# A change to a kernel

A Trainium2 kernel in Tile for eight cores. Each change is traced through the code before it is run; then its result is given, and at the end why.

## The reference

~~~python
import numpy as np
import jax
import jax.numpy as jnp
def _softmax(x, axis=-1):
    return jax.nn.softmax(x, axis=axis)
def _gelu(x):
    return jax.nn.gelu(x, approximate=True)
def _silu(x):
    return jax.nn.silu(x)
def _sigmoid(x):
    return jax.nn.sigmoid(x)
def _layernorm(x, axis=-1, eps=1e-05):
    m = jnp.mean(x, axis=axis, keepdims=True)
    v = jnp.var(x, axis=axis, keepdims=True)
    return (x - m) / jnp.sqrt(v + eps)
def _scatter_add(tgt, idx, src, axis=0):
    return tgt.at[idx].add(src)
def _segment_sum(src, seg, n):
    return jax.ops.segment_sum(src, seg, n)
kernel_name = 'mk_seq_postln_d1_jaxref_r4_20a0b9'
def setup_float32(seed: int=0):
    np.random.seed(seed)
    _w = jnp.asarray
    def _L0_attn_setup():
        import jax, jax.numpy as jnp
        import numpy as np
        HIDDEN = 512
        KEY = 512
        EPS = 1e-05
        key = jax.random.key(0)
        k1, k2, k3 = jax.random.split(key, 3)
        B, S = (4, 512)
        x = jax.random.normal(k1, (B, S, HIDDEN), dtype=jnp.float32)
        bq = 1.0 / np.sqrt(HIDDEN)
        qkv = jax.random.uniform(k2, (HIDDEN, KEY * 3), minval=-bq, maxval=bq, dtype=jnp.float32)
        bo = 1.0 / np.sqrt(KEY)
        o_proj = jax.random.uniform(k3, (KEY, HIDDEN), minval=-bo, maxval=bo, dtype=jnp.float32)
        gamma = jnp.ones((HIDDEN,), dtype=jnp.float32)
        beta = jnp.zeros((HIDDEN,), dtype=jnp.float32)
        return {'x': x, 'qkv': qkv, 'o_proj': o_proj, 'gamma': gamma, 'beta': beta}
    _L0_attn_in = _L0_attn_setup()
    def _L0_ffn_setup():
        import jax, jax.numpy as jnp
        import numpy as np
        TOP_K = 2
        key = jax.random.key(0)
        ks = jax.random.split(key, 5)
        B, S, D, INTER, E = (4, 512, 512, 512, 8)
        x = jax.random.normal(ks[0], (B, S, D), dtype=jnp.float32)
        w1 = jax.random.normal(ks[1], (INTER, D), dtype=jnp.float32) * (1.0 / np.sqrt(D))
        w3 = jax.random.normal(ks[2], (INTER, INTER), dtype=jnp.float32) * (1.0 / np.sqrt(INTER))
        w2 = jax.random.normal(ks[3], (D, INTER), dtype=jnp.float32) * (1.0 / np.sqrt(INTER))
        wr = jax.random.normal(ks[4], (E, D), dtype=jnp.float32) * (1.0 / np.sqrt(D))
        return {'x': x, 'w1': w1, 'w3': w3, 'w2': w2, 'wr': wr}
    _L0_ffn_in = _L0_ffn_setup()
    _d = {'L0_attn_x': _L0_attn_in['x'], 'L0_attn_qkv': _L0_attn_in['qkv'], 'L0_attn_o_proj': _L0_attn_in['o_proj'], 'L0_attn_gamma': _L0_attn_in['gamma'], 'L0_attn_beta': _L0_attn_in['beta'], 'L0_ffn_w1': _L0_ffn_in['w1'], 'L0_ffn_w3': _L0_ffn_in['w3'], 'L0_ffn_w2': _L0_ffn_in['w2'], 'L0_ffn_wr': _L0_ffn_in['wr']}
    _x0 = _d['L0_attn_x']
    _d['L0_attn_x'] = jax.random.normal(jax.random.fold_in(jax.random.key(0), 1), (4, 2048, 512), dtype=_x0.dtype)
    del _x0
    return _d
def reference_float32(L0_attn_x, L0_attn_qkv, L0_attn_o_proj, L0_attn_gamma, L0_attn_beta, L0_ffn_w1, L0_ffn_w3, L0_ffn_w2, L0_ffn_wr):
    def _L0_attn_ref(x, qkv, o_proj, gamma, beta):
        import jax, jax.numpy as jnp
        import numpy as np
        HIDDEN = 512
        KEY = 512
        EPS = 1e-05
        residual = x
        mu = jnp.mean(x, axis=-1, keepdims=True)
        var = jnp.mean((x - mu) ** 2, axis=-1, keepdims=True)
        x_norm = (x - mu) / jnp.sqrt(var + EPS) * gamma + beta
        q = x_norm @ qkv[:, :KEY]
        k = x_norm @ qkv[:, KEY:2 * KEY]
        v = x_norm @ qkv[:, 2 * KEY:]
        scale = 1.0 / jnp.sqrt(jnp.float32(KEY))
        scores = jnp.einsum('bsk,btk->bst', q, k) * scale
        S_len = x.shape[1]
        causal = jnp.tril(jnp.ones((S_len, S_len), dtype=bool))
        scores = jnp.where(causal[None], scores, -jnp.inf)
        attn = jax.nn.softmax(scores, axis=-1)
        out = attn @ v
        out = out @ o_proj
        return out + residual
    def _L0_ffn_ref(x, w1, w3, w2, wr):
        import jax, jax.numpy as jnp
        import numpy as np
        TOP_K = 2
        B, S, D = x.shape
        xr = x.reshape(-1, D)
        route_probs = jax.nn.softmax(xr @ wr.T, axis=-1)
        routes_k, indices_k = jax.lax.top_k(route_probs, TOP_K)
        gates = routes_k / jnp.sum(routes_k, axis=-1, keepdims=True)
        h = jax.nn.silu(xr @ w1.T)
        h = jax.nn.silu(h @ w3.T)
        h = h @ w2.T
        out = jnp.zeros_like(xr)
        for k in range(TOP_K):
            out = out.at[indices_k[:, k]].add(gates[:, k:k + 1] * h)
        return out.reshape(B, S, D)
    x = L0_attn_x
    x = _layernorm(x + _L0_attn_ref(x, L0_attn_qkv, L0_attn_o_proj, L0_attn_gamma, L0_attn_beta), axis=-1)
    x = _layernorm(x + _L0_ffn_ref(x, L0_ffn_w1, L0_ffn_w3, L0_ffn_w2, L0_ffn_wr), axis=-1)
    return x
_drawn_inputs = setup_float32
def setup_float32(seed=0):
    import zlib
    import numpy as np
    out = dict(_drawn_inputs(seed))
    spreads = {'L0_attn_gamma': (1.0, 0.6), 'L0_attn_beta': (0.0, 0.504)}
    factors = {'L0_attn_qkv': 3.067, 'L0_attn_o_proj': 2.912, 'L0_ffn_w1': 8.0, 'L0_ffn_wr': 8.0}
    for name, (base, spread) in spreads.items():
        noise = np.random.default_rng([zlib.crc32(name.encode()), seed]).standard_normal(out[name].shape)
        drawn = base * np.exp(spread * noise) if base else spread * noise
        out[name] = jnp.asarray(drawn.astype(out[name].dtype))
    for name, factor in factors.items():
        out[name] = (out[name] * factor).astype(out[name].dtype)
    return out
def setup_inputs():
    return {k: jnp.asarray(v).astype(jnp.bfloat16) for k, v in setup_float32(0).items()}
def reference(**inputs):
    out = reference_float32(**{k: v.astype(jnp.float32) for k, v in inputs.items()})
    return jax.tree.map(lambda v: v.astype(jnp.bfloat16), out)
~~~

## The kernel

This version passes the check below.

~~~python
import math
from contextlib import ExitStack
import numpy as np
import concourse.bass as bass
from concourse import masks, mybir
from concourse.libnrt import get_dma_mask_from_physical, logical_to_physical_core_id
F32 = mybir.dt.float32
BF16 = mybir.dt.bfloat16
ACT = mybir.ActivationFunctionType
ALU = mybir.AluOpType
AX = mybir.AxisListType
ENG = mybir.EngineType
P = 128
NS = 8
EPS = 1e-5
NEG = -1e30
CHIP = [list(range(8))]
def input_shard_spec():
    blk = ("hbm", ("core_a", "core_b"))
    return {
        "L0_attn_x": (("core_a", "core_b"), None, None),
        "L0_attn_o_proj": (None, "hbm"),
        "L0_ffn_w1": blk,
        "L0_ffn_w3": blk,
        "L0_ffn_w2": blk,
    }
def _mask_table():
    t = np.zeros((2, P, 4 * P), np.float32)
    s = np.arange(P)
    t[:, :, 2 * P:3 * P] = np.where(s[None, :] <= s[:, None], 0.0, NEG)
    t[0, :, 3 * P:] = NEG
    return t
def kernel(tc, ins, outs):
    nc = tc.nc
    out = outs[0]
    x = ins["L0_attn_x"]
    qkv, wo = ins["L0_attn_qkv"], ins["L0_attn_o_proj"]
    gam, bet = ins["L0_attn_gamma"], ins["L0_attn_beta"]
    w1, w3, w2, wr = (ins["L0_ffn_" + n] for n in ("w1", "w3", "w2", "wr"))
    isq = 1.0 / math.sqrt(512.0)
    table = nc.inline_tensor(_mask_table(), name="mask_table")
    with ExitStack() as st:
        const = st.enter_context(tc.sbuf_pool(name="const", bufs=1))
        wk = st.enter_context(tc.sbuf_pool(name="wk", bufs=2))
        sm = st.enter_context(tc.sbuf_pool(name="sm", bufs=8))
        wo_ = st.enter_context(tc.sbuf_pool(name="wo_", bufs=4))
        dr = st.enter_context(tc.tile_pool(name="dr", bufs=1, space=bass.MemoryType.DRAM))
        ps_s = st.enter_context(tc.psum_pool(name="ps_s", bufs=4))
        ps_t = st.enter_context(tc.psum_pool(name="ps_t", bufs=2))
        ps_m = st.enter_context(tc.psum_pool(name="ps_m", bufs=2))
        ident = const.tile([P, P], BF16, name="ident")
        masks.make_identity(nc, ident[:])
        pid_sp = nc.sync.partition_id()
        par_sp = pid_sp % 2
        pid_pool = nc.gpsimd.partition_id()
        nhalf = const.tile([P, 4], F32, name="nhalf")
        nc.gpsimd.memset(nhalf[:], -0.5)
        wqb = const.tile([P, 512], BF16, name="wqb")
        nc.sync.dma_start(wqb[:], qkv.rearrange("(k p) n -> k p n", p=P)[bass.ds(pid_sp // 2, 1), :, 0:512]
                            .rearrange("o p n -> p (o n)"))
        wkb = const.tile([P, 2, 512], BF16, name="wkb")
        nc.sync.dma_start(wkb[:], qkv.rearrange("(h b p) n -> h p b n", h=2, p=P)[bass.ds(par_sp, 1), :, :, 512:1024]
                          .rearrange("o p b n -> p (o b) n"))
        xs = const.tile([P, 16, 512], BF16, name="xs")
        xr = x[0].rearrange("(j two q) f -> two q j f", two=2, q=P)
        xd = xs[:].rearrange("p (j two) f -> p two j f", two=2)
        def xload(w, j0, n):
            sel = par_sp if w == 0 else 1 - par_sp
            nc.sync.dma_start(xd[:, w, j0:j0 + n, :],
                              xr[bass.ds(sel, 1), :, j0:j0 + n, :].rearrange("o q j f -> q (o j) f"))
        xload(0, 0, 1)
        xload(1, 0, 1)
        xload(0, 1, 1)
        xload(1, 1, 1)
        xload(0, 2, 1)
        xload(1, 2, 1)
        wvn = const.tile([P, 512], BF16, name="wvn")
        nc.gpsimd.dma_start(wvn[:], qkv.rearrange("(b p) n -> b p n", p=P)[bass.ds(pid_pool // 2, 1), :, 1024:1536]
                            .rearrange("o p n -> p (o n)"))
        g4 = const.tile([P, 4], BF16, name="g4")
        b4 = const.tile([P, 4], BF16, name="b4")
        nc.gpsimd.dma_start(g4[:], gam.rearrange("(b p) -> p b", p=P))
        nc.gpsimd.dma_start(b4[:], bet.rearrange("(b p) -> p b", p=P))
        mask = const.tile([P, 4 * P], BF16, name="mask")
        nc.gpsimd.dma_start(mask[:], table[bass.ds(pid_pool % 2, 1)].rearrange("o p f -> p (o f)"))
        won = const.tile([P, 4, 256], BF16, name="won")
        nc.sync.dma_start(won[:], wo.rearrange("(b p) n -> p b n", p=P))
        wn = const.tile([P, 3, 2, P], BF16, name="wn")
        for k, w in enumerate((w1, w3, w2)):
            nc.sync.dma_start(wn[:, k], w.rearrange("(b p) n -> p b n", p=P))
        wrs = const.tile([8, 512], BF16, name="wrs")
        iota8 = const.tile([P, 8], F32, name="iota8")
        nc.gpsimd.iota(iota8[:], [[1, 8]], base=0, channel_multiplier=0,
                       allow_small_or_imprecise_dtypes=True)
        frecv = const.tile([P, 8, 32], F32, name="frecv")
        gf = const.tile([P, 4], F32, name="gf")
        wqT = const.tile([P, 4, P], BF16, name="wqT")
        wkT = [const.tile([P, 2, 256], BF16, name="wkT%d" % i) for i in range(2)]
        msh = const.tile([P, 256], BF16, name="msh")
        mall = const.tile([P, 8, 256], BF16, name="mall")
        mm = const.tile([P, 4, 512], BF16, name="mm")
        csb = const.tile([P, 4], F32, name="csb")
        zs = const.tile([P, 16, 512], BF16, name="zs")
        zT = const.tile([P, 4, 2048], BF16, name="zT")
        yT = const.tile([P, 4, 1024], BF16, name="yT")
        wsh = const.tile([P, 4, 256], BF16, name="wsh")
        wall = const.tile([P, 8, 4, 256], BF16, name="wall")
        wvT = const.tile([P, 4, P], BF16, name="wvT")
        bbc = const.tile([P, 4, P], BF16, name="bbc")
        bo = const.tile([P, 512], F32, name="bo")
        xb = const.tile([P, NS, 512], F32, name="xb")
        x1 = const.tile([P, NS, 512], BF16, name="x1")
        x1T = const.tile([P, 4, NS * P], BF16, name="x1T")
        ot = const.tile([P, NS, 512], BF16, name="ot")
        wrT = const.tile([P, 4, 8], BF16, name="wrT")
        gate = const.tile([P, NS, 8], BF16, name="gate")
        lgs = const.tile([P, NS, 8], F32, name="lgs")
        h1 = const.tile([P, 4, NS * P], BF16, name="h1")
        recv = dr.tile([NS, 7, P, 512], BF16, name="recv")
        def wfull(k, b):
            return wall[:, 2 * b:2 * b + 2, k, :]
        def wcols(k, b, c):
            return wall[:, 2 * b + c // 2, k, (c % 2) * P:(c % 2 + 1) * P]
        def m_block(between):
            pt = ps_t.tile([P, 4, P], BF16, name="pt")
            for v in range(4):
                nc.tensor.transpose(pt[:, v, :], wqb[:, v * P:(v + 1) * P], ident[:])
            nc.vector.tensor_copy(wqT[:], pt[:])
            for h in range(2):
                pt = ps_s.tile([P, 2, 2, P], BF16, name="s")
                for v in range(2):
                    for b in range(2):
                        nc.tensor.transpose(pt[:, v, b, :], wkb[:, b, (2 * h + v) * P:(2 * h + v + 1) * P], ident[:])
                if h == 0:
                    nc.scalar.copy(wkT[h][:], pt[:].rearrange("p v b q -> p v (b q)"))
                else:
                    between()
                    nc.vector.tensor_copy(wkT[h][:], pt[:].rearrange("p v b q -> p v (b q)"))
            pm = ps_m.tile([P, 256], F32, name="pm")
            for v in range(4):
                nc.tensor.matmul(pm[:], lhsT=wqT[:, v, :], rhs=wkT[v // 2][:, v % 2, :], start=v == 0, stop=v == 3)
            nc.scalar.mul(msh[:], pm[:], isq)
        def fold_c():
            pc = ps_s.tile([P, 4], F32, name="s")
            for j in range(4):
                for i in range(4):
                    nc.tensor.matmul(pc[:, j:j + 1], lhsT=mall[:, 2 * i + j // 2, (j % 2) * P:(j % 2 + 1) * P],
                                     rhs=b4[:, i:i + 1], start=i == 0, stop=i == 3)
            nc.vector.tensor_tensor(csb[:], pc[:], gf[:], ALU.mult)
        def fold_m():
            for i in range(4):
                src = mall[:, 2 * i:2 * i + 2, :].rearrange("p h c -> p (h c)")
                nc.vector.tensor_scalar(mm[:, i, :], src, gf[:, i:i + 1], None, ALU.mult)
        def prep_blocks():
            pt = ps_t.tile([P, 4, P], BF16, name="pt")
            for v in range(4):
                nc.tensor.transpose(pt[:, v, :], wvn[:, v * P:(v + 1) * P], ident[:])
            nc.scalar.copy(wvT[:], pt[:])
            pt = ps_t.tile([P, 3, 2, P], BF16, name="pt")
            for k in range(3):
                for b in range(2):
                    nc.tensor.transpose(pt[:, k, b, :], wn[:, k, b, :], ident[:])
            nc.scalar.copy(wsh[:, 1:4, :], pt[:].rearrange("p k b q -> p k (b q)"))
        def prep_wvo():
            pw = ps_m.tile([P, 256], F32, name="pm")
            for v in range(4):
                nc.tensor.matmul(pw[:], lhsT=wvT[:, v, :], rhs=won[:, v, :], start=v == 0, stop=v == 3)
            nc.scalar.copy(wsh[:, 0, :], pw[:])
        mvs = {}
        def bn(mv, k, t):
            stt = sm.tile([P, 6], F32, name="stt")
            nc.vector.bn_stats(stt[:], xs[:, t, :])
            nc.vector.bn_aggr(mv[:, k, :], stt[:])
        def rsqrt(mv, n):
            rs = sm.tile([P, n], F32, name="rs")
            nc.gpsimd.tensor_scalar(rs[:], mv[:, :, 1], EPS, None, ALU.add)
            nc.gpsimd.tensor_tensor(rs[:], rs[:], nhalf[:, 0:n], ALU.pow)
            return rs
        def ln_stats(g):
            mv = sm.tile([P, 2, 2], F32, name="mv")
            for t in range(2):
                bn(mv, t, 2 * g + t)
            mvs[g] = (mv, rsqrt(mv, 2))
        def ln_z(g, eng=nc.vector):
            mv, rs = mvs[g]
            for t in range(2):
                eng.tensor_scalar(zs[:, 2 * g + t, :], xs[:, 2 * g + t, :], mv[:, t, 0:1], rs[:, t:t + 1],
                                        ALU.subtract, ALU.mult)
        def double(j):
            nc.gpsimd.tensor_scalar(xb[:, j, :], xs[:, 2 * j, :], 2.0, None, ALU.mult)
        def residual(j):
            nc.gpsimd.tensor_tensor(xb[:, j, :], xb[:, j, :], bo[:], ALU.add)
        def z_transpose(j, copy=nc.scalar.copy):
            pt = ps_t.tile([P, 4, 2, P], BF16, name="pt")
            for t in range(2):
                for b in range(4):
                    nc.tensor.transpose(pt[:, b, t, :], zs[:, 2 * j + t, b * P:(b + 1) * P], ident[:])
            copy(zT[:, :, j * 256:(j + 1) * 256], pt[:].rearrange("p b t q -> p b (t q)"))
        def yproj(j0, n):
            for jb in range(4):
                py = ps_s.tile([P, n * P], F32, name="s")
                for i in range(4):
                    rhs = zT[:, i, j0 * 256:(j0 + n) * 256].rearrange("p (j w q) -> p j w q", w=2, q=P)[:, :, 0, :]
                    nc.tensor.matmul(py[:], lhsT=mm[:, i, jb * P:(jb + 1) * P], rhs=rhs, start=i == 0, stop=i == 3)
                nc.scalar.activation(yT[:, jb, j0 * P:(j0 + n) * P], py[:], ACT.Identity,
                                     scale=gf[:, jb:jb + 1], bias=csb[:, jb:jb + 1])
        S = {}
        def scores(j, then=lambda: None):
            nk = (2 * j + 2) * P
            nch = (nk + 511) // 512
            mx = sm.tile([P, 4], F32, name="mx")
            ss = []
            for c in range(nch):
                lo, hi = c * 512, min(nk, c * 512 + 512)
                s = ps_s.tile([P, 512], F32, name="s")
                last = c == nch - 1
                for b in range(4):
                    nc.tensor.matmul(s[:, 0:hi - lo], lhsT=yT[:, b, j * P:(j + 1) * P], rhs=zT[:, b, lo:hi],
                                     start=b == 0, stop=b == 3)
                if last:
                    n = hi - lo
                    nc.vector.tensor_tensor_reduce(s[:, 0:n], s[:, 0:n], mask[:, 512 - n:512], 1.0, -3e38,
                                                   ALU.add, ALU.max, mx[:, c:c + 1])
                else:
                    nc.vector.reduce_max(mx[:, c:c + 1], s[:, 0:hi - lo], axis=AX.X)
                ss.append((s, lo, hi))
                if c == 0:
                    then()
            S[j] = dict(ss=ss, mx=mx, nch=nch)
        def expo(j):
            d = S[j]
            nch = d["nch"]
            nm = sm.tile([P, 1], F32, name="nm")
            nc.vector.tensor_reduce(nm[:], d["mx"][:, 0:nch], axis=AX.X, op=ALU.max, negate=True)
            pr = wk.tile([P, 2048], BF16, name="pr")
            l4 = sm.tile([P, 4], F32, name="l4")
            for c, (s, lo, hi) in enumerate(d["ss"]):
                nc.scalar.activation(pr[:, lo:hi], s[:, 0:hi - lo], ACT.Exp, bias=nm[:], scale=1.0,
                                     accum_out=l4[:, c:c + 1])
            d.update(pr=pr, l4=l4)
        def ptrans(j):
            d = S[j]
            prT = wk.tile([P, 16, P], BF16, name="prT")
            nt = 2 * j + 2
            for t0 in range(0, nt, 8):
                n = min(8, nt - t0)
                pt = ps_t.tile([P, 8, P], BF16, name="pt")
                for t in range(n):
                    nc.tensor.transpose(pt[:, t, :], d["pr"][:, (t0 + t) * P:(t0 + t + 1) * P], ident[:])
                if t0 == 0:
                    nc.vector.tensor_copy(prT[:, t0:t0 + n, :], pt[:, 0:n, :])
                else:
                    nc.scalar.copy(prT[:, t0:t0 + n, :], pt[:, 0:n, :])
            d["prT"] = prT
        def av(j):
            d = S[j]
            nt = 2 * j + 2
            po = ps_m.tile([P, 4, P], F32, name="pm")
            for b in range(4):
                for t in range(nt):
                    nc.tensor.matmul(po[:, b, :], lhsT=zs[:, t, b * P:(b + 1) * P], rhs=d["prT"][:, t, :],
                                     start=t == 0, stop=t == nt - 1)
            ls = sm.tile([P, 1], F32, name="ls")
            nc.vector.reduce_sum(ls[:], d["l4"][:, 0:d["nch"]], axis=AX.X)
            ri = sm.tile([P, 1], F32, name="ri")
            nc.vector.reciprocal(ri[:], ls[:])
            oT = wo_.tile([P, 4, P], BF16, name="oT")
            nc.vector.tensor_tensor(oT[:], po[:], gf[:].unsqueeze(2).to_broadcast([P, 4, P]), ALU.mult)
            d.update(oT=oT, ri=ri)
        def wvo(j):
            d = S[j]
            pu = ps_m.tile([P, 512], F32, name="pm")
            for b in range(4):
                nc.tensor.matmul(pu[:], lhsT=d["oT"][:, b, :], rhs=wfull(0, b), start=b == 0, stop=b == 3)
            u = wo_.tile([P, 512], F32, name="u")
            nc.vector.scalar_tensor_tensor(u[:], pu[:], d["ri"][:], xb[:, j, :], ALU.mult, ALU.add)
            stt = sm.tile([P, 6], F32, name="stt")
            mv = sm.tile([P, 2], F32, name="mv2")
            nc.vector.bn_stats(stt[:], u[:])
            nc.vector.bn_aggr(mv[:], stt[:])
            rr = sm.tile([P, 2], F32, name="rr")
            nc.gpsimd.tensor_scalar(rr[:, 0:1], mv[:, 1:2], EPS, None, ALU.add)
            nc.gpsimd.tensor_scalar(rr[:, 1:2], mv[:, 1:2], 1.0 + EPS, EPS * EPS, ALU.mult, ALU.add)
            nc.gpsimd.tensor_tensor(rr[:], rr[:], nhalf[:, 0:2], ALU.pow)
            d.update(u=u, mv=mv, rr=rr)
        def norm_x(j):
            d = S[j]
            mv, rr, u = d["mv"], d["rr"], d["u"]
            nc.vector.tensor_scalar(x1[:, j, :], u[:], mv[:, 0:1], rr[:, 0:1], ALU.subtract, ALU.mult)
            nb = sm.tile([P, 1], F32, name="nb")
            nc.gpsimd.tensor_scalar(nb[:], mv[:, 0:1], rr[:, 1:2], -1.0, ALU.mult, ALU.mult)
            d["nb"] = nb
        def norm_o(j):
            d = S[j]
            nc.scalar.activation(ot[:, j, :], d["u"][:], ACT.Identity, scale=d["rr"][:, 1:2], bias=d["nb"][:])
        def x1_transpose(j):
            pt = ps_t.tile([P, 4, P], BF16, name="pt")
            for b in range(4):
                nc.tensor.transpose(pt[:, b, :], x1[:, j, b * P:(b + 1) * P], ident[:])
            nc.vector.tensor_copy(x1T[:, :, j * P:(j + 1) * P], pt[:])
        def logits(g):
            pl = ps_m.tile([P, 4, 8], F32, name="pm")
            for t in range(4):
                j = 4 * g + t
                for b in range(4):
                    nc.tensor.matmul(pl[:, t, :], lhsT=x1T[:, b, j * P:(j + 1) * P], rhs=wrT[:, b, :],
                                     start=b == 0, stop=b == 3)
            nc.vector.tensor_copy(lgs[:, 4 * g:4 * g + 4, :], pl[:])
        def gates(g):
            js = slice(4 * g, 4 * g + 4)
            m8 = sm.tile([P, 4, 8], F32, name="m8")
            i8 = sm.tile([P, 4, 8], mybir.dt.uint32, name="i8")
            for t in range(4):
                nc.vector.max(m8[:, t, :], lgs[:, 4 * g + t, :])
                nc.vector.max_index(i8[:, t, :], m8[:, t, :], lgs[:, 4 * g + t, :])
            idf = sm.tile([P, 4, 2], F32, name="idf")
            nc.vector.tensor_copy(idf[:], i8[:, :, 0:2])
            df = sm.tile([P, 4], F32, name="df")
            nc.vector.tensor_tensor(df[:], m8[:, :, 0], m8[:, :, 1], ALU.subtract)
            th = sm.tile([P, 4], F32, name="th")
            nc.scalar.activation(th[:], df[:], ACT.Tanh, scale=0.5)
            gg = sm.tile([P, 4, 2], F32, name="gg")
            nc.vector.tensor_scalar(gg[:, :, 0], th[:], 0.5, 0.5, ALU.mult, ALU.add)
            nc.vector.tensor_scalar(gg[:, :, 1], th[:], -0.5, 0.5, ALU.mult, ALU.add)
            oh = sm.tile([P, 2, 4, 8], F32, name="oh")
            for k in range(2):
                nc.vector.tensor_tensor(oh[:, k], iota8[:].unsqueeze(1).to_broadcast([P, 4, 8]),
                                        idf[:, :, k:k + 1].to_broadcast([P, 4, 8]), ALU.is_equal)
                nc.vector.tensor_tensor(oh[:, k], oh[:, k], gg[:, :, k:k + 1].to_broadcast([P, 4, 8]), ALU.mult)
            nc.vector.tensor_tensor(gate[:, js, :], oh[:, 0], oh[:, 1], ALU.add)
        def ffn1(j0, n, ibs=range(4)):
            w = slice(j0 * P, (j0 + n) * P)
            for ib in ibs:
                ph = ps_s.tile([P, n * P], F32, name="s")
                for b in range(4):
                    nc.tensor.matmul(ph[:], lhsT=wcols(1, b, ib), rhs=x1T[:, b, w], start=b == 0, stop=b == 3)
                nc.scalar.activation(h1[:, ib, w], ph[:], ACT.Silu)
        def ffn2(j):
            ph = ps_s.tile([P, 512], F32, name="s")
            for b in range(4):
                nc.tensor.matmul(ph[:], lhsT=h1[:, b, j * P:(j + 1) * P], rhs=wfull(2, b),
                                 start=b == 0, stop=b == 3)
            h2 = wk.tile([P, 512], BF16, name="h2")
            nc.scalar.activation(h2[:], ph[:], ACT.Silu)
            S[j]["h2"] = h2
        facc = []
        def facc_add(j):
            if not facc:
                facc.append(ps_m.tile([P, 4, 8], F32, name="pm"))
            for b in range(4):
                nc.tensor.matmul(facc[0][:, b, :], lhsT=S[j]["h2"][:, b * P:(b + 1) * P], rhs=gate[:, j, :],
                                 start=j == 0 and b == 0, stop=j == NS - 1 and b == 3, skip_group_check=True)
        outr = out.rearrange("b (j two q) f -> b two j q f", two=2, q=P)
        def send(cc, arm, dst_ap, src_ap, sem):
            dst = logical_to_physical_core_id(arm.logical - arm.logical % 8)
            cc.remote_dma(dst_ap, src_ap, remote_sem=sem, pid=dst % 8, routing_id=arm.pa.rid,
                          dma_engine_mask=get_dma_mask_from_physical(arm.pa.phys, dst))
        def arrivals(arm):
            return sum(get_dma_mask_from_physical(logical_to_physical_core_id(arm.logical + r),
                                                  arm.pa.phys).bit_count() for r in range(1, 8))
        def gather(cc, j):
            for arm in tc.SwitchCoreId([ENG.Pool], n=128):
                me = arm.logical % 8
                if me:
                    if j < NS:
                        send(cc, arm, recv[j, me - 1], ot[:, j, :], cc.sems[j])
                    else:
                        send(cc, arm, frecv[:, me, :], frecv[:, 0, :], cc.sems[NS])
                    continue
                if j == 0:
                    cc.wait_entry_barrier(synchronizes=[recv[:], frecv[:]])
                    nc.gpsimd.dma_start(outr[0, 0, 0, 8:P], ot[8:P, 0, :])
                elif j < NS:
                    nc.gpsimd.dma_start(outr[0, 0, j], ot[:, j, :])
                if j > 0:
                    cc.wait_inc(cc.sems[j - 1], arrivals(arm), acquire=[recv[j - 1]])
                    nc.gpsimd.dma_start(outr[0, 1, j - 1], recv[j - 1, 0])
                    nc.gpsimd.dma_start(outr[1:4, :, j - 1], recv[j - 1, 1:7].rearrange("(b t) q f -> b t q f", t=2))
                if j == NS:
                    cc.wait_inc(cc.sems[NS], arrivals(arm), acquire=[frecv[:]])
        ordered = {ENG.PE, ENG.Activation, ENG.DVE, ENG.Pool}
        with tc.manual_schedule(engines=ordered):
            warm = sm.tile([P, 1], F32, name="warm")
            nc.vector.memset(warm[:], 0.0)
            nc.scalar.activation(warm[:], warm[:], ACT.Exp)
            mv01 = sm.tile([P, 4, 2], F32, name="mv01")
            m_block(lambda: bn(mv01, 0, 0))
            with tc.collective(replica_groups=CHIP, shared_outs=[mall[:]], sems=1) as cc:
                inc = cc.remote_dma_broadcast_einops(mall[:], msh[:], remote_sem=cc.sems[0], repeat="R p f -> S p R f")
                cc.wait_inc(cc.sems[0], inc, acquire=[mall[:]])
            nc.gpsimd.memset(xs[0:1, 6:16, 0:1], 0.0)
            xload(0, 3, 1)
            xload(1, 3, 1)
            for j0 in (4, 6):
                xload(0, j0, 2)
                xload(1, j0, 2)
            nc.sync.dma_start(wrs[:], wr[:, :])
            for t in range(1, 4):
                bn(mv01, t, t)
            rs01 = rsqrt(mv01, 4)
            for g in range(2):
                mvs[g] = (mv01[:, 2 * g:2 * g + 2, :], rs01[:, 2 * g:2 * g + 2])
            prep_blocks()
            ln_z(0)
            z_transpose(0)
            ln_z(1)
            nc.vector.tensor_copy(gf[:], g4[:])
            z_transpose(1, nc.vector.tensor_copy)
            prep_wvo()
            with tc.collective(replica_groups=CHIP, shared_outs=[wall[:]], sems=1) as cc:
                inc = cc.remote_dma_broadcast_einops(
                    wall[:].rearrange("p r k c -> p r (k c)"), wsh[:].rearrange("p k c -> p (k c)"),
                    remote_sem=cc.sems[0], repeat="R p f -> S p R f")
                cc.wait_inc(cc.sems[0], inc, acquire=[wall[:]])
            fold_m()
            fold_c()
            ln_stats(2)
            nc.gpsimd.memset(frecv[:], 0.0)
            yproj(0, 2)
            ln_z(2)
            ln_stats(3)
            scores(0)
            expo(0)
            z_transpose(2)
            scores(1)
            ln_z(3)
            expo(1)
            ln_stats(4)
            z_transpose(3)
            ln_z(4)
            ln_stats(5)
            ln_z(5, nc.gpsimd)
            ln_stats(6)
            yproj(2, 2)
            ptrans(0)
            ln_z(6, nc.gpsimd)
            z_transpose(4)
            ptrans(1)
            ln_stats(7)
            av(0)
            double(0)
            double(1)
            z_transpose(5)
            scores(2)
            expo(2)
            av(1)
            ln_z(7)
            yproj(4, 2)
            ptrans(2)
            nc.vector.tensor_copy(bbc[:], b4[:].unsqueeze(2).to_broadcast([P, 4, P]))
            double(2)
            scores(3)
            expo(3)
            z_transpose(6)
            av(2)
            double(3)
            double(4)
            pb = ps_m.tile([P, 512], F32, name="pm")
            for b in range(4):
                nc.tensor.matmul(pb[:], lhsT=bbc[:, b, :], rhs=wfull(0, b), start=b == 0, stop=b == 3)
            nc.vector.tensor_copy(bo[:], pb[:])
            residual(0)
            residual(1)
            z_transpose(7)
            ptrans(3)
            wvo(0)
            yproj(6, 2)
            residual(2)
            double(5)
            norm_x(0)
            scores(4)
            expo(4)
            av(3)
            wvo(1)
            residual(3)
            double(6)
            ptr = ps_m.tile([P, 4, 8], BF16, name="pm")
            for b in range(4):
                nc.tensor.transpose(ptr[:, b, :], wrs[:, b * P:(b + 1) * P], ident[0:8, 0:8])
            nc.vector.tensor_copy(wrT[:], ptr[:])
            ptrans(4)
            norm_x(1)
            with tc.collective(replica_groups=CHIP, shared_outs=[recv[:], frecv[:]], sems=NS + 1) as cc:
                wvo(2)
                norm_o(0)
                gather(cc, 0)
                residual(4)
                double(7)
                scores(5)
                expo(5)
                norm_x(2)
                x1_transpose(0)
                x1_transpose(1)
                av(4)
                norm_o(1)
                gather(cc, 1)
                ptrans(5)
                wvo(3)
                norm_o(2)
                gather(cc, 2)
                wvo(4)
                residual(5)
                scores(6, then=lambda: norm_x(3))
                expo(6)
                norm_x(4)
                x1_transpose(2)
                x1_transpose(3)
                av(5)
                norm_o(3)
                gather(cc, 3)
                ptrans(6)
                logits(0)
                wvo(5)
                residual(6)
                norm_o(4)
                scores(7, then=lambda: norm_x(5))
                expo(7)
                residual(7)
                gather(cc, 4)
                x1_transpose(4)
                x1_transpose(5)
                av(6)
                norm_o(5)
                ptrans(7)
                gates(0)
                wvo(6)
                gather(cc, 5)
                ffn1(0, 4)
                norm_x(6)
                av(7)
                norm_o(6)
                x1_transpose(6)
                ffn2(0)
                gather(cc, 6)
                wvo(7)
                ffn2(1)
                ffn1(4, 3)
                norm_x(7)
                facc_add(0)
                ffn2(2)
                facc_add(1)
                norm_o(7)
                x1_transpose(7)
                ffn2(3)
                logits(1)
                gather(cc, 7)
                ffn1(7, 1)
                facc_add(2)
                gates(1)
                ffn2(4)
                facc_add(3)
                ffn2(5)
                ffn2(6)
                facc_add(4)
                ffn2(7)
                for t in range(5, NS):
                    facc_add(t)
                nc.vector.tensor_copy(frecv[:, 0, :], facc[0][:].rearrange("p b e -> p (b e)"))
                gather(cc, NS)
            fsum = const.tile([P, 32], BF16, name="fsum")
            with nc.allow_low_precision(reason="only the stored sum is rounded, for the matmul"):
                nc.vector.tensor_reduce(fsum[:], frecv[:].rearrange("p r c -> p c r"), axis=AX.X, op=ALU.add)
            pf = ps_s.tile([8, 512], F32, name="s")
            nc.tensor.matmul(pf[:], lhsT=ident[:, 0:8], rhs=x1[:, 0, :], start=True, stop=False)
            pg = ps_m.tile([P, 4, 8], F32, name="pm")
            for c in range(4):
                for b in range(4):
                    nc.tensor.matmul(pg[:, c, :], lhsT=wcols(3, b, c), rhs=fsum[:, b * 8:(b + 1) * 8],
                                     start=b == 0, stop=b == 3)
            gsb = const.tile([P, 4, 8], BF16, name="gsb")
            nc.vector.tensor_copy(gsb[:], pg[:])
            for c in range(4):
                nc.tensor.matmul(pf[:, c * P:(c + 1) * P], lhsT=gsb[:, c, :], rhs=ident[:], start=False, stop=c == 3)
            st8 = const.tile([8, 6], F32, name="st8")
            mv8 = const.tile([8, 2], F32, name="mv8")
            r8 = const.tile([8, 1], F32, name="r8")
            nc.vector.bn_stats(st8[:], pf[:])
            nc.vector.bn_aggr(mv8[:], st8[:])
            nc.gpsimd.tensor_scalar(r8[:], mv8[:, 1:2], EPS, None, ALU.add)
            nc.gpsimd.tensor_tensor(r8[:], r8[:], nhalf[0:8, 0:1], ALU.pow)
            fo = const.tile([8, 512], BF16, name="fo")
            nc.vector.tensor_scalar(fo[:], pf[:], mv8[:, 0:1], r8[:], ALU.subtract, ALU.mult)
            nc.sync.dma_start(out[0, 0:8, :], fo[:])
~~~

## The check

Each version is built for the chip and then run in the instruction-level simulator with its race detector on. The run must end, and the outputs must be finite and agree with the reference within bounds. A version can fail by a data race, a semaphore race, a deadlock, NaN or inf, wrong values, a read of memory that it has not written, or a refusal by the build. The simulator fills memory that was never written with NaN and refuses most reads of bytes that still belong to an earlier tile. Tile gives a tile its slot at its first write; tiles of one tag take their slots in the order in which the code first writes them, while other ready work may be reordered; a deadlock over slots is found when the kernel is built.

## Change 1, to the kernel above

~~~diff
--- before.py
+++ after.py
@@ -74,15 +74,16 @@
         xload(1, 1, 1)
         xload(0, 2, 1)
         xload(1, 2, 1)
+        gl = const.tile([P, 1], BF16, name="gl")
+        bl = const.tile([P, 1], BF16, name="bl")
+        nc.gpsimd.dma_start(gl[:], gam.rearrange("(b p) -> p b", p=P)[:, bass.ds(pid_pool // 2, 1)])
+        nc.gpsimd.dma_start(bl[:], bet.rearrange("(b p) -> p b", p=P)[:, bass.ds(pid_pool // 2, 1)])
         wvn = const.tile([P, 512], BF16, name="wvn")
         nc.gpsimd.dma_start(wvn[:], qkv.rearrange("(b p) n -> b p n", p=P)[bass.ds(pid_pool // 2, 1), :, 1024:1536]
                             .rearrange("o p n -> p (o n)"))
         g4 = const.tile([P, 4], BF16, name="g4")
         b4 = const.tile([P, 4], BF16, name="b4")
-        nc.gpsimd.dma_start(g4[:], gam.rearrange("(b p) -> p b", p=P))
-        nc.gpsimd.dma_start(b4[:], bet.rearrange("(b p) -> p b", p=P))
         mask = const.tile([P, 4 * P], BF16, name="mask")
-        nc.gpsimd.dma_start(mask[:], table[bass.ds(pid_pool % 2, 1)].rearrange("o p f -> p (o f)"))
         won = const.tile([P, 4, 256], BF16, name="won")
         nc.sync.dma_start(won[:], wo.rearrange("(b p) n -> p b n", p=P))
         wn = const.tile([P, 3, 2, P], BF16, name="wn")
@@ -96,9 +97,11 @@
         gf = const.tile([P, 4], F32, name="gf")
         wqT = const.tile([P, 4, P], BF16, name="wqT")
         wkT = [const.tile([P, 2, 256], BF16, name="wkT%d" % i) for i in range(2)]
-        msh = const.tile([P, 256], BF16, name="msh")
-        mall = const.tile([P, 8, 256], BF16, name="mall")
-        mm = const.tile([P, 4, 512], BF16, name="mm")
+        msh = const.tile([P, 130], F32, name="msh")
+        mall = const.tile([P, 8, 130], F32, name="mall")
+        mm = mall[:, :, 0:128].bitcast(BF16)
+        gls = const.tile([P, 1], F32, name="gls")
+        dsb = const.tile([P, 4], BF16, name="dsb")
         csb = const.tile([P, 4], F32, name="csb")
         zs = const.tile([P, 16, 512], BF16, name="zs")
         zT = const.tile([P, 4, 2048], BF16, name="zT")
@@ -126,6 +129,11 @@
             for v in range(4):
                 nc.tensor.transpose(pt[:, v, :], wqb[:, v * P:(v + 1) * P], ident[:])
             nc.vector.tensor_copy(wqT[:], pt[:])
+            pd = ps_s.tile([P, 4], F32, name="s")
+            for v in range(4):
+                nc.tensor.matmul(pd[:, v:v + 1], lhsT=wqb[:, v * P:(v + 1) * P], rhs=bl[:], start=True, stop=True)
+            nc.vector.tensor_scalar(gls[:], gl[:], isq, None, ALU.mult)
+            nc.vector.tensor_scalar(dsb[:], pd[:], isq, None, ALU.mult)
             for h in range(2):
                 pt = ps_s.tile([P, 2, 2, P], BF16, name="s")
                 for v in range(2):
@@ -136,26 +144,27 @@
                 else:
                     between()
                     nc.vector.tensor_copy(wkT[h][:], pt[:].rearrange("p v b q -> p v (b q)"))
+            pc = ps_s.tile([P, 2], F32, name="s")
+            for h in range(2):
+                for v in range(4):
+                    nc.tensor.matmul(pc[:, h:h + 1], lhsT=wkT[v // 2][:, v % 2, h * P:(h + 1) * P],
+                                     rhs=dsb[:, v:v + 1], start=v == 0, stop=v == 3)
+            nc.scalar.copy(msh[:, 128:130], pc[:])
             pm = ps_m.tile([P, 256], F32, name="pm")
             for v in range(4):
                 nc.tensor.matmul(pm[:], lhsT=wqT[:, v, :], rhs=wkT[v // 2][:, v % 2, :], start=v == 0, stop=v == 3)
-            nc.scalar.mul(msh[:], pm[:], isq)
+            nc.scalar.activation(msh[:, 0:128].bitcast(BF16), pm[:], ACT.Identity, scale=gls[:])
         def fold_c():
-            pc = ps_s.tile([P, 4], F32, name="s")
-            for j in range(4):
-                for i in range(4):
-                    nc.tensor.matmul(pc[:, j:j + 1], lhsT=mall[:, 2 * i + j // 2, (j % 2) * P:(j % 2 + 1) * P],
-                                     rhs=b4[:, i:i + 1], start=i == 0, stop=i == 3)
-            nc.vector.tensor_tensor(csb[:], pc[:], gf[:], ALU.mult)
-        def fold_m():
-            for i in range(4):
-                src = mall[:, 2 * i:2 * i + 2, :].rearrange("p h c -> p (h c)")
-                nc.vector.tensor_scalar(mm[:, i, :], src, gf[:, i:i + 1], None, ALU.mult)
-        def prep_blocks():
+            cs = sm.tile([P, 2, 2], F32, name="cs")
+            nc.vector.tensor_reduce(cs[:], mall[:, :, 128:130].rearrange("p (i h) c -> p h c i", h=2),
+                                    axis=AX.X, op=ALU.add)
+            nc.vector.tensor_tensor(csb[:], cs[:].rearrange("p h c -> p (h c)"), gf[:], ALU.mult)
+        def prep_v():
             pt = ps_t.tile([P, 4, P], BF16, name="pt")
             for v in range(4):
                 nc.tensor.transpose(pt[:, v, :], wvn[:, v * P:(v + 1) * P], ident[:])
             nc.scalar.copy(wvT[:], pt[:])
+        def prep_w():
             pt = ps_t.tile([P, 3, 2, P], BF16, name="pt")
             for k in range(3):
                 for b in range(2):
@@ -165,7 +174,7 @@
             pw = ps_m.tile([P, 256], F32, name="pm")
             for v in range(4):
                 nc.tensor.matmul(pw[:], lhsT=wvT[:, v, :], rhs=won[:, v, :], start=v == 0, stop=v == 3)
-            nc.scalar.copy(wsh[:, 0, :], pw[:])
+            nc.vector.tensor_copy(wsh[:, 0, :], pw[:])
         mvs = {}
         def bn(mv, k, t):
             stt = sm.tile([P, 6], F32, name="stt")
@@ -201,7 +210,7 @@
                 py = ps_s.tile([P, n * P], F32, name="s")
                 for i in range(4):
                     rhs = zT[:, i, j0 * 256:(j0 + n) * 256].rearrange("p (j w q) -> p j w q", w=2, q=P)[:, :, 0, :]
-                    nc.tensor.matmul(py[:], lhsT=mm[:, i, jb * P:(jb + 1) * P], rhs=rhs, start=i == 0, stop=i == 3)
+                    nc.tensor.matmul(py[:], lhsT=mm[:, 2 * i + jb // 2, (jb % 2) * P:(jb % 2 + 1) * P], rhs=rhs, start=i == 0, stop=i == 3)
                 nc.scalar.activation(yT[:, jb, j0 * P:(j0 + n) * P], py[:], ACT.Identity,
                                      scale=gf[:, jb:jb + 1], bias=csb[:, jb:jb + 1])
         S = {}
@@ -383,8 +392,10 @@
             warm = sm.tile([P, 1], F32, name="warm")
             nc.vector.memset(warm[:], 0.0)
             nc.scalar.activation(warm[:], warm[:], ACT.Exp)
-            mv01 = sm.tile([P, 4, 2], F32, name="mv01")
-            m_block(lambda: bn(mv01, 0, 0))
+            mv0 = sm.tile([P, 2, 2], F32, name="mv")
+            m_block(lambda: bn(mv0, 0, 0))
+            bn(mv0, 1, 1)
+            mvs[0] = (mv0, rsqrt(mv0, 2))
             with tc.collective(replica_groups=CHIP, shared_outs=[mall[:]], sems=1) as cc:
                 inc = cc.remote_dma_broadcast_einops(mall[:], msh[:], remote_sem=cc.sems[0], repeat="R p f -> S p R f")
                 cc.wait_inc(cc.sems[0], inc, acquire=[mall[:]])
@@ -395,40 +406,42 @@
                 xload(0, j0, 2)
                 xload(1, j0, 2)
             nc.sync.dma_start(wrs[:], wr[:, :])
-            for t in range(1, 4):
-                bn(mv01, t, t)
-            rs01 = rsqrt(mv01, 4)
-            for g in range(2):
-                mvs[g] = (mv01[:, 2 * g:2 * g + 2, :], rs01[:, 2 * g:2 * g + 2])
-            prep_blocks()
+            ln_stats(1)
+            nc.gpsimd.dma_start(g4[:], gam.rearrange("(b p) -> p b", p=P))
+            nc.gpsimd.dma_start(mask[:], table[bass.ds(pid_pool % 2, 1)].rearrange("o p f -> p (o f)"))
+            nc.gpsimd.dma_start(b4[:], bet.rearrange("(b p) -> p b", p=P))
+            prep_v()
             ln_z(0)
             z_transpose(0)
             ln_z(1)
+            mv2 = sm.tile([P, 2, 2], F32, name="mv")
+            bn(mv2, 0, 4)
+            z_transpose(1, nc.vector.tensor_copy)
+            prep_w()
             nc.vector.tensor_copy(gf[:], g4[:])
-            z_transpose(1, nc.vector.tensor_copy)
+            fold_c()
+            bn(mv2, 1, 5)
+            mvs[2] = (mv2, rsqrt(mv2, 2))
+            yproj(0, 2)
             prep_wvo()
             with tc.collective(replica_groups=CHIP, shared_outs=[wall[:]], sems=1) as cc:
                 inc = cc.remote_dma_broadcast_einops(
                     wall[:].rearrange("p r k c -> p r (k c)"), wsh[:].rearrange("p k c -> p (k c)"),
                     remote_sem=cc.sems[0], repeat="R p f -> S p R f")
                 cc.wait_inc(cc.sems[0], inc, acquire=[wall[:]])
-            fold_m()
-            fold_c()
-            ln_stats(2)
-            nc.gpsimd.memset(frecv[:], 0.0)
-            yproj(0, 2)
+            ln_stats(3)
             ln_z(2)
-            ln_stats(3)
             scores(0)
             expo(0)
             z_transpose(2)
+            ln_stats(4)
             scores(1)
+            expo(1)
             ln_z(3)
-            expo(1)
-            ln_stats(4)
+            nc.gpsimd.memset(frecv[:], 0.0)
             z_transpose(3)
+            ln_stats(5)
             ln_z(4)
-            ln_stats(5)
             ln_z(5, nc.gpsimd)
             ln_stats(6)
             yproj(2, 2)
~~~

### Trace

1. The hunks, in order.
 - Setup: new `gl`, `bl`, both `[P, 1]` BF16, loaded on Pool's queue. The `g4`, `b4` and `mask` loads leave setup.
 - Tiles: `msh` becomes `[P, 130]` F32 and `mall` `[P, 8, 130]` F32. `mm` becomes a BF16 view of `mall`. New `gls` and `dsb`.
 - `m_block`: PSUM tiles `pd` and `pc` under tag `s`, and a scaled activation into `msh`.
 - `fold_c` becomes a reduction, `fold_m` goes, and `prep_blocks` splits into `prep_v` and `prep_w`. The `wsh[:, 0, :]` copy moves to DVE.
 - `yproj` indexes `mm` as eight blocks of 256.
 - Schedule: statistics per group under tag `mv`, three Pool DMAs after the first collective, `fold_c` and `yproj(0, 2)` before the second, and a later memset of `frecv`.

2. Layout of the packed tile. `msh[:, 0:128].bitcast(BF16)` is 512 bytes, so 256 BF16 elements, which matches `pm` at `[P, 256]`. Columns 128:130 hold two F32 values, written by `nc.scalar.copy(msh[:, 128:130], pc[:])`. All 520 bytes of a row are written before the broadcast reads `msh[:]`. `mm` has shape `[P, 8, 256]` with a row step of 260 BF16 elements. Row 7 starts at byte 3640 and its data ends at 4152, inside 4160. Starts are multiples of 520, so the 2-byte and 4-byte alignments hold.

3. Is the broadcast consistent? Source and destination are both F32 with 130 columns, under the unchanged pattern `"R p f -> S p R f"`. The copy does not cast, so BF16 pairs travel as bits. `acquire=[mall[:]]` covers the whole tile, including the bytes that `mm` views. The view is made before the first write, but it names the same tile, as `xd` does for `xs`. How the builder records an overlap through a bitcast is not printed; the view's bytes lie in `mall`.

4. Is the index in `yproj` right? Core r holds row block r // 2 (from `pid_sp // 2`) and column half r % 2 (from `par_sp`). For i=0, jb=0: row 0, columns 0:128. For i=1, jb=2: row 2+1=3, columns 0:128, which is block 1, half 1, first 128. For i=3, jb=3: row 7, columns 128:256. The old `mm[:, i, jb*P:...]` joined rows 2i and 2i+1 into 512 columns, so the same block is picked.

5. Scaling. Formerly a row of `mm` was gamma times (isq times M). Now `gls` is `gl * isq`, and `scale=gls[:]` acts per partition of `pm`, whose partitions are rows of Wq's block. `gl` takes column `pid_pool // 2` of the `p b` view of gamma, the same block number. One rounding replaces two, so precision does not fall.

6. The bias vector. `pd[:, v]` is `wqb[:, vblock].T @ bl`, so partition is v and the sum runs over this core's 128 input features. `dsb` is that times isq. `pc[:, h]` sums over v=0..3 `wkT[v//2][:, v%2, h*P:(h+1)*P].T @ dsb[:, v]`, giving 128 key features of sub-block h. Column block j is 2*half+sub. `fold_c` views r as `(i h)`: for h=1, c=0 it adds rows 1, 3, 5, 7 at column 128. Flattening `(h c)` gives j=2. The old `fold_c` summed `mall[:, 2*i + j//2, ...]` against `b4[:, i]`; the mathematics agrees, and `csb` still takes the factor `gf`. Rounding `dsb` to BF16 is comparable to rounding M before.

7. PSUM flags. `pd` uses `start=True, stop=True` for four columns of one bank. A later start clears bits and not data, by the Trainium skill's PSUM page, and no earlier column is accumulated again. In `pc` the h=0 chain ends at v=3 before h=1 starts. Both are safe.

8. Could tag `s` with 4 slots deadlock? First writes are `pd`, `pt` h=0, `pt` h=1, `pc`: four tiles, each read by DVE or ACT. The first `py` reuses `pd`'s slot, freed by the `dsb` write. DVE runs `wqT`, `gls`, `dsb`, `bn(mv0, 0, 0)`, `wkT[1]`; PE runs the `wqb` transposes, `pd`, the `wkb` transposes, `pc`, `pm`; ACT runs `wkT[0]`, the `pc` copy, the `pm` activation. No engine waits on something placed behind its own waiter.

9. Operand legality. The `dsb` scale has one PSUM input and an SBUF output on DVE. `gls` is `[P, 1]` F32 in SBUF. `cs` reads three free dims with steps 130, 1 and 260, within partitions, and is F32, so no low-precision reduction arises. Pool touches no PSUM. All starts are partition 0, so the Trainium skill's quadrant hazard on VectorE does not apply.

10. First reads against moved writes. `gf` copies `g4`, whose DMA now stands before `prep_v()`. `mask` is first read in `scores(0)` and `b4` in `bbc`, both later. `fold_c` no longer reads `b4`. Do these Pool DMAs sit behind a wait that needs them? They follow the first collective, whose send reads only `msh`, which depends on `gl` and `bl` from setup. No cycle.

11. Statistics. `bn(mv0, 1, 1)` and `ln_stats(1)` read xs tiles 1 to 3, and `mv2` reads 4 and 5; the three early pairs of `xload` fill tiles 0 to 5. Pool's memset touches only tiles 6:16. Tag `mv` gets groups 0, 1, 2 and 3 to 7, eight tiles for 8 slots, and `rs` likewise eight. `mvs[2]` is complete before `ln_z(2)`.

12. The second collective. Its source needs `prep_w` (ACT) and `wsh[:, 0, :]` (DVE). PE order is `prep_v`, `z_transpose(0)`, `z_transpose(1)`, `prep_w`, `yproj(0, 2)`, `prep_wvo`. `yproj` needs `csb`, which needs `mall` and `gf`, both available. Pool before its send runs `rsqrt(mv2, 2)`, fed by `bn(mv2, 1, 5)`, which precedes the `wsh` copy on DVE. Every core reaches its send without the others' `wsh`. Tag `pt` rotates two slots, each freed by a copy placed before the next need.

13. `frecv`: the memset now comes after the wall wait but still precedes `gather(cc, 0)` on Pool. `ln_stats(5)` on Pool follows it without dependence. For `ln_z(3)`, `rsqrt` of group 3 stands earlier on Pool.

14. Names and space. No call of `fold_m` or `prep_blocks` remains, and `mv01` is gone. `mm`'s 4096 bytes are freed against about 72 added in `msh` and `mall` plus small tiles, so space shrinks.

15. Weighing. No fault follows from the printed lines. The riskiest access is the `mm` read in `yproj` through a bitcast of bytes that other cores wrote; `cc.wait_inc(cc.sems[0], inc, acquire=[mall[:]])` closes it. What remains is the builder's treatment of a bitcast on a strided slice. The forecast is a pass.

Verdict before the run: it passes the check (chance of passing: 82 in 100).

### Result

The version passed the check.

## Why change 1 passed

A near version produced NaN or inf:

~~~text
concourse.bass_interp.WorkerFailure: Worker process crashed during simulation: 1 (exit code 1), 3 (exit code 1), 6 (exit code 1), 7 (exit code 1)
Worker 1 raised bass_rust.NonfiniteError: msh_162 has 3 nan elements, 0.009014423076923078%
(The other workers' errors are in this exception's `raised`, and on stderr.)
~~~

From that version to this one:

~~~diff
--- before.py
+++ after.py
@@ -98,6 +98,7 @@
         wqT = const.tile([P, 4, P], BF16, name="wqT")
         wkT = [const.tile([P, 2, 256], BF16, name="wkT%d" % i) for i in range(2)]
-        msh = const.tile([P, 260], BF16, name="msh")
-        mall = const.tile([P, 8, 260], BF16, name="mall")
+        msh = const.tile([P, 130], F32, name="msh")
+        mall = const.tile([P, 8, 130], F32, name="mall")
+        mm = mall[:, :, 0:128].bitcast(BF16)
         gls = const.tile([P, 1], F32, name="gls")
         dsb = const.tile([P, 4], BF16, name="dsb")
@@ -149,12 +150,12 @@
                     nc.tensor.matmul(pc[:, h:h + 1], lhsT=wkT[v // 2][:, v % 2, h * P:(h + 1) * P],
                                      rhs=dsb[:, v:v + 1], start=v == 0, stop=v == 3)
-            nc.scalar.copy(msh[:, 256:260].bitcast(F32), pc[:])
+            nc.scalar.copy(msh[:, 128:130], pc[:])
             pm = ps_m.tile([P, 256], F32, name="pm")
             for v in range(4):
                 nc.tensor.matmul(pm[:], lhsT=wqT[:, v, :], rhs=wkT[v // 2][:, v % 2, :], start=v == 0, stop=v == 3)
-            nc.scalar.activation(msh[:, 0:256], pm[:], ACT.Identity, scale=gls[:])
+            nc.scalar.activation(msh[:, 0:128].bitcast(BF16), pm[:], ACT.Identity, scale=gls[:])
         def fold_c():
             cs = sm.tile([P, 2, 2], F32, name="cs")
-            nc.vector.tensor_reduce(cs[:], mall[:, :, 256:260].bitcast(F32).rearrange("p (i h) c -> p h c i", h=2),
+            nc.vector.tensor_reduce(cs[:], mall[:, :, 128:130].rearrange("p (i h) c -> p h c i", h=2),
                                     axis=AX.X, op=ALU.add)
             nc.vector.tensor_tensor(csb[:], cs[:].rearrange("p h c -> p (h c)"), gf[:], ALU.mult)
@@ -210,5 +211,5 @@
                 for i in range(4):
                     rhs = zT[:, i, j0 * 256:(j0 + n) * 256].rearrange("p (j w q) -> p j w q", w=2, q=P)[:, :, 0, :]
-                    nc.tensor.matmul(py[:], lhsT=mall[:, 2 * i + jb // 2, (jb % 2) * P:(jb % 2 + 1) * P], rhs=rhs, start=i == 0, stop=i == 3)
+                    nc.tensor.matmul(py[:], lhsT=mm[:, 2 * i + jb // 2, (jb % 2) * P:(jb % 2 + 1) * P], rhs=rhs, start=i == 0, stop=i == 3)
                 nc.scalar.activation(yT[:, jb, j0 * P:(j0 + n) * P], py[:], ACT.Identity,
                                      scale=gf[:, jb:jb + 1], bias=csb[:, jb:jb + 1])
~~~

The delicate place is one tile carrying two dtypes: BF16 products and the two F32 sums of `pc`. In this version `msh` is declared F32. `nc.scalar.copy(msh[:, 128:130], pc[:])` fills columns 128:130 in the tile's own dtype, and `msh[:, 0:128].bitcast(BF16)` lays 256 BF16 values as pairs. An F32 word made of such a pair takes its exponent from the upper BF16, so it is NaN or inf only if that BF16 is.

The near version declared `msh` as `[P, 260]` BF16 and wrote the sums through `msh[:, 256:260].bitcast(F32)`. Its low half-words are arbitrary mantissa bits; one with all eight exponent bits set and a nonzero mantissa reads as BF16 NaN. The message fits: `msh_162 has 3 nan elements`, and 3 / (128 × 260) = 0.009014423%. Each core holds 256 such low halves, and roughly 1 in 256 patterns qualifies, so about one hit per core is to be expected. Workers 1, 3, 6 and 7 crashed; the message prints the error of worker 1 alone.

The deciding rule, taken from code and message together, is that the finite check tests each operand in the dtype of the view through which it is read; the broadcast reads `msh[:]` without a bitcast, so the whole tile was counted as BF16. The sums themselves were finite: this version computes them with the same instructions, and its F32 `msh` passed. The near version on a chip: not run.

The trace in hindsight. The forecast was right. Steps 2 to 4 decided it: sizes, bit transport and block index hold. No step asked in which dtype the finite check reads `msh`, so the real risk stayed open.

Step 6 is false at "partition is v": v is the column, the partition a key feature within block v. It is false at "giving 128 key features": `pc` sums over key features and yields 128 input features, rows of Wk.

Step 13 is false at "now comes after the wall wait": the memset already stood after that `cc.wait_inc`, which holds no engine; it now follows `ln_z(3)`.

Step 3 left the builder's tracking of the bitcast unprinted; the pass settles that for the simulator.

To carry over. When a change packs two dtypes into one tile, check every stored bit pattern in the dtype of each view through which an instruction or a DMA reads it, which is the tile's declared dtype where the read takes no bitcast: finite BF16 pairs stay finite as F32, but an F32 split into BF16 halves can read as NaN.
